# Attention and MoE kernel: PSUM banks re-split between scores and PV, evacuation work moved to ScalarE, expert down-projection weights re-strided, slot-fill DMAs rescheduled

A Trainium2 kernel in raw Bass, reviewed for correctness before it was run.

## The reference

~~~python
import numpy as np
import jax
import jax.numpy as jnp
def _softmax(x, axis=-1):
    return jax.nn.softmax(x, axis=axis)
def _gelu(x):
    return jax.nn.gelu(x, approximate=True)
def _silu(x):
    return jax.nn.silu(x)
def _sigmoid(x):
    return jax.nn.sigmoid(x)
def _layernorm(x, axis=-1, eps=1e-05):
    m = jnp.mean(x, axis=axis, keepdims=True)
    v = jnp.var(x, axis=axis, keepdims=True)
    return (x - m) / jnp.sqrt(v + eps)
def _scatter_add(tgt, idx, src, axis=0):
    return tgt.at[idx].add(src)
def _segment_sum(src, seg, n):
    return jax.ops.segment_sum(src, seg, n)
kernel_name = 'mk_seq_postln_d1_jaxref_r8_093476'
def setup_inputs(seed: int=0):
    np.random.seed(seed)
    _w = jnp.asarray
    def _L0_attn_setup():
        import jax, jax.numpy as jnp
        import numpy as np
        HIDDEN = 256
        HEADS = 16
        HEAD_DIM = HIDDEN // HEADS
        NEG = -10000000000.0
        key = jax.random.key(seed)
        k1, k2, k3 = jax.random.split(key, 3)
        x = jax.random.normal(k1, (2, 256, HIDDEN), dtype=jnp.float32)
        w_qkv = jax.random.normal(k2, (HIDDEN, 3 * HIDDEN), dtype=jnp.float32) / np.sqrt(HIDDEN)
        w_out = jax.random.normal(k3, (HIDDEN, HIDDEN), dtype=jnp.float32) / np.sqrt(HIDDEN)
        return {'x': x, 'w_qkv': w_qkv, 'w_out': w_out}
    _L0_attn_in = _L0_attn_setup()
    def _L0_ffn_setup():
        import jax, jax.numpy as jnp
        import numpy as np
        NUM_EXPERTS = 32
        TOP_K = 4
        HIDDEN = 256
        INTER = 96
        key = jax.random.key(seed)
        k1, k2, k3, k4 = jax.random.split(key, 4)
        hidden_states = jax.random.normal(k1, (4, 64, HIDDEN), dtype=jnp.float32)
        gate = jax.random.normal(k2, (HIDDEN, NUM_EXPERTS), dtype=jnp.float32) * 0.02
        gate_up_proj = jax.random.normal(k3, (NUM_EXPERTS, HIDDEN, 2 * INTER), dtype=jnp.float32) * 0.02
        down_proj = jax.random.normal(k4, (NUM_EXPERTS, INTER, HIDDEN), dtype=jnp.float32) * 0.02
        return {'hidden_states': hidden_states, 'gate': gate, 'gate_up_proj': gate_up_proj, 'down_proj': down_proj}
    _L0_ffn_in = _L0_ffn_setup()
    _d = {'L0_attn_x': _L0_attn_in['x'], 'L0_attn_w_qkv': _L0_attn_in['w_qkv'], 'L0_attn_w_out': _L0_attn_in['w_out'], 'L0_ffn_gate': _L0_ffn_in['gate'], 'L0_ffn_gate_up_proj': _L0_ffn_in['gate_up_proj'], 'L0_ffn_down_proj': _L0_ffn_in['down_proj']}
    _x0 = _d['L0_attn_x']
    _d['L0_attn_x'] = jax.random.normal(jax.random.fold_in(jax.random.key(seed), 1), (4, 512, 256), dtype=_x0.dtype)
    del _x0
    return _d
def reference(L0_attn_x, L0_attn_w_qkv, L0_attn_w_out, L0_ffn_gate, L0_ffn_gate_up_proj, L0_ffn_down_proj):
    def _L0_attn_ref(x, w_qkv, w_out):
        import jax, jax.numpy as jnp
        import numpy as np
        HIDDEN = 256
        HEADS = 16
        HEAD_DIM = HIDDEN // HEADS
        NEG = -10000000000.0
        b, s, _ = x.shape
        qkv = x @ w_qkv
        qkv = qkv.reshape(b, s, 3, HEADS, HEAD_DIM)
        q, k, v = (qkv[:, :, 0], qkv[:, :, 1], qkv[:, :, 2])
        scale = jnp.sqrt(jnp.float32(HEAD_DIM)).astype(x.dtype)
        q = q / scale
        scores = jnp.einsum('bqhd,bkhd->bhqk', q, k)
        causal_mask = jnp.arange(s)[:, None] >= jnp.arange(s)[None, :]
        scores = jnp.where(causal_mask[None, None], scores, NEG)
        attn = jax.nn.softmax(scores, axis=-1)
        out = jnp.einsum('bhqk,bkhd->bqhd', attn, v).reshape(b, s, HIDDEN)
        return out @ w_out
    def _L0_ffn_ref(hidden_states, gate, gate_up_proj, down_proj):
        import jax, jax.numpy as jnp
        import numpy as np
        NUM_EXPERTS = 32
        TOP_K = 4
        HIDDEN = 256
        INTER = 96
        batch_size = hidden_states.shape[0]
        x = hidden_states.reshape(-1, HIDDEN)
        num_tokens = x.shape[0]
        router_logits = jnp.einsum('TD,DE->TE', x, gate)
        routing_weights = jax.nn.softmax(router_logits.astype(jnp.float32), axis=-1)
        top_k_weights, top_k_indices = jax.lax.top_k(routing_weights, TOP_K)
        top_k_weights = top_k_weights / top_k_weights.sum(axis=-1, keepdims=True)
        top_k_weights = top_k_weights.astype(x.dtype)
        router_weights = jnp.zeros((num_tokens, NUM_EXPERTS), dtype=x.dtype)
        token_indices = jnp.broadcast_to(jnp.arange(num_tokens)[:, None], top_k_indices.shape)
        router_weights = router_weights.at[token_indices, top_k_indices].set(top_k_weights)
        gate_up = jnp.einsum('TD,EDF->TEF', x, gate_up_proj)
        g, u = jnp.split(gate_up, 2, axis=-1)
        gated = u * jax.nn.silu(g)
        next_states = jnp.einsum('TEF,EFD->TED', gated, down_proj)
        next_states = (next_states * router_weights[..., None]).sum(axis=1)
        return next_states.reshape(batch_size, -1, HIDDEN)
    x = L0_attn_x
    x = _layernorm(x + _L0_attn_ref(x, L0_attn_w_qkv, L0_attn_w_out), axis=-1)
    x = _layernorm(x + _L0_ffn_ref(x, L0_ffn_gate, L0_ffn_gate_up_proj, L0_ffn_down_proj), axis=-1)
    return x
_drawn_inputs = setup_inputs
def setup_inputs(seed=0):
    import zlib
    import numpy as np
    out = dict(_drawn_inputs(seed))
    spreads = {}
    factors = {'L0_ffn_gate': 8.0, 'L0_ffn_gate_up_proj': 8.0, 'L0_ffn_down_proj': 8.0}
    for name, (base, spread) in spreads.items():
        noise = np.random.default_rng([zlib.crc32(name.encode()), seed]).standard_normal(out[name].shape)
        drawn = base * np.exp(spread * noise) if base else spread * noise
        out[name] = jnp.asarray(drawn.astype(out[name].dtype))
    for name, factor in factors.items():
        out[name] = (out[name] * factor).astype(out[name].dtype)
    return out
~~~

## The kernel before

This version passed the check below.

~~~python
from contextlib import ExitStack
import concourse.bass as bass
from concourse import mybir
ALU = mybir.AluOpType
ACT = mybir.ActivationFunctionType
AX = mybir.AxisListType
F32 = mybir.dt.float32
BF16 = mybir.dt.bfloat16
I32 = mybir.dt.int32
B, S, D = 4, 512, 256
H, HD = 16, 16
NE, FF = 32, 96
NT = B * S // 128
EPS = 1e-5
RG = 3
LAG = 5
NPT = 2
TOPK = 4
TILES = B * S * TOPK // 128 + NE - 1
CAP = B * S + 128
ROW = D + 4
NXG = 14
NY = 6
PADDING = 1 << 20
LN_EXP_SET = 6
class Queue:
    def __init__(self, sem):
        self.sem = sem
        self.count = 0
        self.items = []
        self.seen = {}
    def wait(self, *tickets):
        for t in tickets:
            if t is None:
                continue
            sem, value = t
            if self.seen.get(id(sem), 0) < value:
                self.seen[id(sem)] = value
                self.items.append(lambda e, sem=sem, value=value: e.wait_ge(sem, value))
    def put(self, fn, *tickets):
        self.wait(*tickets)
        self.items.append(fn)
    def do(self, fn, *tickets):
        self.wait(*tickets)
        self.count += 1
        self.items.append(lambda e: fn(e).then_inc(self.sem, 1))
        return (self.sem, self.count)
    def dma(self, fn, lane, *tickets):
        self.wait(*tickets)
        lane.count += 16
        self.items.append(lambda e: fn(e).then_inc(lane.sem, 16))
        return (lane.sem, lane.count)
    def run(self, e):
        for item in self.items:
            item(e)
class Lane:
    def __init__(self, sem):
        self.sem = sem
        self.count = 0
def build(nc, x, w_qkv, w_out, gate, gup, dwn, out):
    ctx = ExitStack()
    with ctx:
        def sb(name, shape, dt):
            return ctx.enter_context(nc.sbuf_tensor(name, shape, dt))
        def sem(name):
            return ctx.enter_context(nc.semaphore(name))
        base = (nc.sbuf_base + 63) // 64 * 64
        region = 159 * 1024
        sb("region", [128, (region + 64) // 4], F32)
        place = [base]
        def at(name, shape, dt):
            n = 2 if dt == BF16 else 4
            for d in shape[1:]:
                n *= d
            t = nc.alloc_sbuf_tensor_at(name, shape, dt, offset=place[0])
            place[0] += (n + 63) // 64 * 64
            assert place[0] <= base + region, (name, place[0] - base)
            return t
        X = sb("X", [128, NT, D], F32)
        GT = sb("GT", [128, 2, NE], F32)
        MX = sb("MX", [128, 2, 8, 4], F32)
        NM = sb("NM", [32, 2, 2, 128], BF16)
        ST = sb("ST", [128, NT, 6], F32)
        MV = sb("MV", [128, NT, 2], F32)
        RS = sb("RS", [128, NT], F32)
        RZ = sb("RZ", [128, NT], F32)
        VE = sb("VE", [128, NT], F32)
        idf = sb("idf", [128, 128], F32)
        idb = sb("idb", [128, 128], BF16)
        mneg = sb("mneg", [128, 128], BF16)
        X1T = sb("X1T", [128, 2, S], F32)
        XP = sb("XP", [128, 2, TOPK, ROW], F32)
        LG = sb("LG", [128, 4, NE], F32)
        T8 = sb("T8", [128, 4, 8], F32)
        IX = sb("IX", [128, 4, 8], mybir.dt.uint32)
        IE = sb("IE", [128, 16], F32)
        OH = sb("OH", [128, 16, NE], F32)
        MB = sb("MB", [128, NT, NE], BF16)
        POS = sb("POS", [128, 4, NE], F32)
        BASE = sb("BASE", [128, 2, NE], F32)
        RF = sb("RF", [128, 16], F32)
        RI = sb("RI", [128, 2, 16], I32)
        EW = sb("EW", [128, 4, TOPK], F32)
        SW = sb("SW", [128, 4], F32)
        DS = sb("DS", [128, NT * TOPK], I32)
        iot = sb("iot", [128, NE], F32)
        jcol = sb("jcol", [128, 1], F32)
        ones = sb("ones", [128, 128], BF16)
        low = sb("low", [128, 128], BF16)
        ui = sb("ui", [NE, 2 * NE], BF16)
        onef = sb("onef", [128, NE], F32)
        pad = sb("pad", [128, ROW], F32)
        NC = sb("NC", [NE, 4], F32)
        NI = sb("NI", [NE, 2], I32)
        NB = sb("NB", [NE, 128], BF16)
        EN = sb("EN", [128, 2 * NE], F32)
        JK = sb("JK", [128, 2, NE], F32)
        TF = sb("TF", [128, 8], F32)
        TI = sb("TI", [128, 4], I32)
        FI = sb("FI", [1, NE], I32)
        DM = sb("DM", [1, 1], F32)
        GU = at("GU", [128, NE * 2 * 2 * FF], F32)
        DN = at("DN", [FF, NE * D], F32)
        XG = at("XG", [128, NXG, ROW], F32)
        XGT = at("XGT", [128, 2, 2, 128], F32)
        SG = at("SG", [128, 2, FF], F32)
        HH = at("HH", [128, 2, FF], F32)
        HT = at("HT", [FF, 2, 128], F32)
        Y = at("Y", [128, NY, D], F32)
        place[0] = base + NE // 2 * 2 * 2 * FF * 4
        PT = at("PT", [128, NPT, 5, 512], F32)
        QS = at("QS", [128, RG, 8, S], BF16)
        KS = at("KS", [128, RG, 8, S], BF16)
        XT = at("XT", [128, 2, 2, S], F32)
        WQ = at("WQ", [128, 2, 3 * D], F32)
        PA = at("PA", [128, 2, 3, 512], BF16)
        RE = at("RE", [128, 2, 512], F32)
        V = at("V", [128, 2, 4, H // 2, 7 * HD], F32)
        AT = at("AT", [128, 2, 2, 512], F32)
        WO = at("WO", [128, 2, D], F32)
        RC = at("RC", [128, 512], F32)
        place[0] = base
        YL = at("YL", [128, NT // 2, 2, TOPK, D], F32)
        PS = ctx.enter_context(nc.psum_tensor("PS", [128, 8, 512], F32))
        SC = nc.dram_tensor("scratch_qk", [2, 3, 256, B * S], BF16)
        XS = nc.dram_tensor("scratch_slots", [NE * CAP + 128, ROW], F32)
        YK = nc.dram_tensor("scratch_y", [B * S * TOPK, D], F32)
        pe, act, dve, pool, sp = (Queue(sem(f"s_{n}")) for n in ("pe", "act", "dve", "pool", "sp"))
        lanes = {}
        def lane(name):
            if name not in lanes:
                lanes[name] = Lane(sem(f"l_{name}"))
            return lanes[name]
        z2 = pool.do(lambda e: e.memset(ones[:, :], 1.0))
        z0 = pool.do(lambda e: e.memset(idf[:, :], 1.0))
        t_idf = pool.do(lambda e: e.affine_select(out=idf[:, :], in_=idf[:, :], compare_op=ALU.is_equal, fill=0.0,
                                                  base=0, pattern=[[1, 128]], channel_multiplier=-1), z0)
        z1 = pool.do(lambda e: e.memset(mneg[:, :], 0.0))
        t_mneg = pool.do(lambda e: e.affine_select(out=mneg[:, :], in_=mneg[:, :], compare_op=ALU.is_ge, fill=-1e30,
                                                   base=0, pattern=[[-1, 128]], channel_multiplier=1), z1)
        t_idb = pool.do(lambda e: e.tensor_copy(idb[:, :], idf[:, :]), t_idf)
        act.put(lambda e: e.add_instruction(mybir.InstLoadActFuncSet(
            name=nc.get_next_instruction_name(), engine=mybir.EngineType.Activation, act_func_set_id=LN_EXP_SET,
            ins=[], outs=[])))
        xr = x.rearrange("b (t p) d -> p (b t) d", p=128)
        t_x = []
        for b in range(B):
            t_x.append(sp.dma(lambda e, b=b: e.dma_start(X[:, 4 * b:4 * b + 4, :], xr[:, 4 * b:4 * b + 4, :]), lane(f"x{b}")))
            if b == 0:
                t_wq = sp.dma(lambda e: e.dma_start(WQ[:, :, :], w_qkv.rearrange("(c p) n -> p c n", p=128)), lane("wq"))
        t_low = pool.do(lambda e: e.affine_select(out=low[:, :], in_=ones[:, :], compare_op=ALU.is_gt, fill=0.0,
                                                  base=0, pattern=[[1, 128]], channel_multiplier=-1), z2)
        z3 = pool.do(lambda e: e.affine_select(out=ui[:, 0:NE], in_=ones[0:NE, 0:NE], compare_op=ALU.is_ge, fill=0.0,
                                               base=0, pattern=[[1, NE]], channel_multiplier=-1), z2)
        t_ui = pool.do(lambda e: e.affine_select(out=ui[:, NE:2 * NE], in_=ones[0:NE, 0:NE], compare_op=ALU.is_equal,
                                                 fill=0.0, base=0, pattern=[[1, NE]], channel_multiplier=-1), z3)
        t_iot = pool.do(lambda e: e.iota(iot[:, :], pattern=[[1, NE]], base=0, channel_multiplier=0,
                                         allow_small_or_imprecise_dtypes=True))
        t_jcol = pool.do(lambda e: e.iota(jcol[:, :], pattern=[[0, 1]], base=0, channel_multiplier=1,
                                          allow_small_or_imprecise_dtypes=True))
        t_ds = pool.do(lambda e: e.iota(DS[:, :], pattern=[[128 * TOPK, NT], [1, TOPK]], base=0,
                                        channel_multiplier=TOPK))
        t_onef = pool.do(lambda e: e.memset(onef[:, :], 1.0))
        z4 = pool.do(lambda e: e.memset(pad[:, :], 0.0))
        t_pad = pool.do(lambda e: e.memset(pad[:, D + 1:D + 2].bitcast(I32), PADDING), z4)
        t_xp0 = pool.do(lambda e: e.memset(XP[:, :, :, D + 2:ROW], 0.0))
        t_base = {-1: dve.do(lambda e: e.tensor_scalar(BASE[:, 1, :], iot[:, :], float(CAP), None, ALU.mult), t_iot)}
        gu4 = GU[:, :].rearrange("p (x c n) -> p x c n", x=NE, c=2)
        def load_gu(a, b, name, *tickets):
            for c in range(2):
                t = sp.dma(lambda e, c=c: e.dma_start(
                    gu4[:, a:b, c, :], gup[a:b, 128 * c:128 * c + 128, :].rearrange("x p n -> p x n")),
                    lane(name), *tickets)
            return t
        for n in range(2):
            t_one = sp.dma(lambda e, n=n: e.dma_start(
                KS[96 + n:97 + n, :, :, :].rearrange("p r h (q c) -> p (r h q) c", c=128),
                ones[0:4 * 8 * RG, :]), lane("one"), z2)
        for o in (1, 2, 3, 5, 6):
            t_v1 = pool.do(lambda e, o=o: e.memset(V[:, :, :, :, HD * o:HD * o + HD], float(o in (2, 6))))
        misc = {"n": 0, 6: None, 7: None}
        def misc_bank():
            misc["n"] += 1
            return 6 + misc["n"] % 2
        flip = {"n": 0}
        def evac(o, i, *tickets, both=False):
            flip["n"] += 1
            if flip["n"] % 2:
                return act.do(lambda e: e.activation(o, i, ACT.Copy), *tickets)
            return dve.do(lambda e: e.tensor_copy(o, i), *tickets)
        t_xt = {}
        xt_free = {}
        def unit_xt(b, c):
            k = misc_bank()
            for q in range(4):
                t = pe.do(lambda e, q=q: e.transpose(PS[:, k, 128 * q:128 * q + 128],
                                                     X[:, 4 * b + q, 128 * c:128 * c + 128], idf[:, :]),
                          misc[k], t_idf, t_x[b])
            misc[k] = t_xt[b, c] = evac(XT[:, b % 2, c, :], PS[:, k, :], t, xt_free.get(b - 2))
        part = {"n": 0, "free": [None, None], "re": [None, None]}
        t_sc = {}
        def unit_qk(b, m):
            k = misc_bank()
            for c in range(2):
                t = pe.do(lambda e, c=c: e.matmul(PS[:, k, :], WQ[:, c, 128 * m:128 * m + 128],
                                                  XT[:, b % 2, c, :], start=(c == 0), stop=(c == 1)),
                          misc[k], t_wq, t_xt[b, c])
            r = part["n"] % 2
            part["n"] += 1
            sc = 0.25 if m < 2 else 1.0
            t1 = act.do(lambda e: e.activation(PA[:, r, 0, :], PS[:, k, :], ACT.Copy, scale=sc), t, part["free"][r])
            t2 = dve.do(lambda e: e.scalar_tensor_tensor(out=RE[:, r, :], in0=PS[:, k, :], scalar=sc,
                                                         in1=PA[:, r, 0, :], op0=ALU.mult, op1=ALU.subtract),
                        t1, part["re"][r])
            misc[k] = t2
            t3 = (pool if b else dve).do(lambda e: e.tensor_copy(PA[:, r, 1, :], RE[:, r, :]), t2, part["free"][r])
            t4 = pool.do(lambda e: e.tensor_tensor(PA[:, r, 2, :], RE[:, r, :], PA[:, r, 1, :], ALU.subtract), t3)
            part["re"][r] = t4
            rows = 128 * (m % 2)
            part["free"][r] = t_sc[b, m] = sp.dma(
                lambda e: e.dma_start(SC[m // 2, :, rows:rows + 128, S * b:S * b + S].rearrange("q f t -> f q t"),
                                      PA[:, r, :, :]), lane(f"sc{r}"), t1, t4)
        t_v = {}
        def unit_v(b, half):
            k = misc_bank()
            for q in range(2):
                tt = 4 * b + 2 * half + q
                for c in range(2):
                    t = pe.do(lambda e, q=q, c=c, tt=tt: e.matmul(
                        PS[:, k, 256 * q:256 * q + 256], XT[:, b % 2, c, 128 * (tt % 4):128 * (tt % 4) + 128],
                        WQ[:, c, 512:768], start=(c == 0), stop=(c == 1)), misc[k], t_wq, t_xt[b, c])
            xt_free[b] = t
            for o in range(2):
                t1 = act.do(lambda e, o=o: e.activation(
                    V[:, b % 2, 2 * half:2 * half + 2, :, 4 * HD * o:4 * HD * o + HD],
                    PS[:, k, :].rearrange("p (q m x d) -> p q m x d", q=2, x=2, d=HD)[:, :, :, o, :],
                    ACT.Copy), t, t_v1, pv_done.get(8 * (b - 1) - 1))
            misc[k] = t_v[b, half] = t1
        KPART = [0, 0, 0, 1, 1, 2]
        QPART = [0, 1, 2, 0, 1, 0]
        t_ld = {}
        st_done = {}
        mx_done = {}
        def load_group(g):
            b, half = g // 2, g % 2
            r = g % RG
            w = [st_done.get(g - RG)]
            for n, (dst, parts, m) in enumerate(((QS, QPART, half), (KS, KPART, 2 + half))):
                for s in range(6):
                    src = SC[n, parts[s], 128 * half:128 * half + 128, S * b:S * b + S]
                    t = sp.dma(lambda e, dst=dst, s=s, src=src: e.dma_start(
                        dst[16 * s:16 * s + 16, r, :, :], src.rearrange("(h d) t -> d h t", d=HD)),
                        lane(f"ld{r}"), t_sc[b, m], *w)
            t_ld[g] = t
        bank_mx = [None, None]
        mx_free = [None, None]
        nmx = {"n": 0}
        def max_unit(i, u):
            g, r = i // 4, (i // 4) % RG
            k = nmx["n"] % 2
            nmx["n"] += 1
            h0 = 2 * (i % 4)
            if u < 2:
                todo = [(h0 + u, 3, 0)]
            elif u < 4:
                todo = [(h0 + u - 2, 2, 0), (h0 + u - 2, 0, 384)]
            else:
                todo = [(h0, 1, 0), (h0 + 1, 1, 256)]
            for h, qt, at in todo:
                n = 128 * (qt + 1)
                pe.put(lambda e, h=h, qt=qt, at=at, n=n: e.matmul(
                    PS[:, k, at:at + n], QS[0:96, r, h, 128 * qt:128 * qt + 128], KS[0:96, r, h, 0:n],
                    start=True, stop=True), bank_mx[k], t_ld[g])
                t = pe.do(lambda e, at=at, n=n: e.matmul(
                    PS[:, k, at + n - 128:at + n], idb[:, :], mneg[:, :], start=False, stop=True,
                    skip_group_check=True), t_idb, t_mneg)
            w = (t, mx_free[g % 2])
            M = MX[:, g % 2, :, :]
            if u < 4:
                for h, qt, at in todo:
                    n = 128 * (qt + 1)
                    t = dve.do(lambda e, h=h, qt=qt, at=at, n=n: e.tensor_reduce(
                        M[:, h, qt:qt + 1], PS[:, k, at:at + n], AX.X, ALU.max), *w)
            else:
                t = dve.do(lambda e: e.tensor_reduce(
                    M[:, h0:h0 + 2, 1], PS[:, k, :].rearrange("p (h n) -> p h n", h=2), AX.X, ALU.max), *w)
            bank_mx[k] = mx_done[g] = t
        nm_free = [None, None]
        t_nm = {}
        def send_max(g):
            r = g % RG
            k = misc_bank()
            t = pe.do(lambda e: e.transpose(PS[0:32, k, 0:128], MX[:, g % 2, :, :].rearrange("p h q -> p (h q)"),
                                            idf[:, :]), misc[k], mx_done[g], t_idf)
            mx_free[g % 2] = t
            t1 = dve.do(lambda e: e.tensor_scalar(NM[:, g % 2, 0, :], PS[0:32, k, 0:128], -1.0, None, ALU.mult),
                        t, nm_free[g % 2])
            t2 = dve.do(lambda e: e.scalar_tensor_tensor(
                out=NM[:, g % 2, 1, :], in0=PS[0:32, k, 0:128], scalar=-1.0, in1=NM[:, g % 2, 0, :],
                op0=ALU.mult, op1=ALU.subtract), t1)
            misc[k] = t2
            for n in range(2):
                t = sp.dma(lambda e, n=n: e.dma_start(
                    QS[96 + n:97 + n, r, :, :].rearrange("p h (q c) -> p (h q) c", c=128),
                    NM[:, g % 2, n, :]), lane(f"nm{g % 2}"), t2, st_done.get(g - RG))
            nm_free[g % 2] = t_nm[g] = t
        bank_st = [None] * 3
        nst = {"n": 0}
        pv_done = {}
        t_p = {}
        def st_unit(p, u):
            g, r, h0 = p // 4, (p // 4) % RG, 2 * (p % 4)
            k = nst["n"] % 3
            nst["n"] += 1
            if u < 2:
                todo = [(h0 + u, 0, 0)]
            elif u < 4:
                todo = [(h0 + u - 2, 1, 0), (h0 + u - 2, 3, 384)]
            else:
                todo = [(h0, 2, 0), (h0 + 1, 2, 256)]
            for h, j, at in todo:
                n = 512 - 128 * j
                t = pe.do(lambda e, h=h, j=j, at=at, n=n: e.matmul(
                    PS[:, 2 + k, at:at + n], KS[0:98, r, h, 128 * j:128 * j + 128], QS[0:98, r, h, 128 * j:512],
                    start=True, stop=True), bank_st[k], t_ld[g], t_nm[g], t_one)
            if u == 4:
                st_done[g] = t
            o = PT[:, p % NPT, u, :]
            t = act.do(lambda e: e.activation(o, PS[:, 2 + k, :], ACT.Exp), t, pv_done.get(p - NPT))
            bank_st[k] = t
            d = o.rearrange("p (a c) -> p a c", c=128)
            d = d[:, 0:1, :] if u < 2 else (d[:, 0:4:3, :] if u < 4 else d[:, 0:4:2, :])
            t_p[p, u] = pool.do(lambda e: e.affine_select(
                out=d, in_=d, compare_op=ALU.is_ge, fill=0.0, base=0,
                pattern=[[0, 1 if u < 2 else 2], [1, 128]], channel_multiplier=-1), t)
        bank_pv = [None]
        rc_free = [None]
        at_done = {}
        at_free = {}
        t_x1 = {}
        PV_SPLIT = [0, 2, 4, 6, 7, 8]
        def pv_unit(p, n):
            b, m = p // 8, p % 8
            todo = []
            for h in range(2):
                todo += [(h, 0, h, 0), (h, 1, 2 + h, 0), (h, 3, 2 + h, 384), (h, 2, 4, 256 * h)]
            todo.sort(key=lambda x: x[2])
            for i in range(PV_SPLIT[n], PV_SPLIT[n + 1]):
                h, j, u, at = todo[i]
                c = 512 - 128 * j
                t = pe.do(lambda e, i=i, h=h, j=j, u=u, at=at, c=c: e.matmul(
                    PS[0:64, 5, 128 * j:512], V[:, b % 2, j, m, 3 * HD * h:3 * HD * h + 4 * HD],
                    PT[:, p % NPT, u, at:at + c], start=(i == 0), stop=True, skip_group_check=(i > 0)),
                    bank_pv[0], t_p[p, u], t_v[b, j // 2], t_v1)
            if n < 4:
                return
            pv_done[p] = t
            q = 32 * (m % 4)
            o = AT[:, b % 2, m // 4, :]
            t1 = dve.do(lambda e: e.tensor_copy(o[q:q + 32, :], PS[0:32, 5, :]), t, at_free.get(b - 2))
            t2 = dve.do(lambda e: e.tensor_copy(RC[q:q + 32, :], PS[32:64, 5, :]), t, rc_free[0])
            bank_pv[0] = t2
            if m % 4 == 3:
                for s in range(2):
                    c = slice(256 * s, 256 * s + 256)
                    t = dve.do(lambda e, c=c: e.reciprocal(RC[:, c], RC[:, c]), t2)
                    at_done[b, s] = rc_free[0] = dve.do(lambda e, c=c: e.tensor_tensor(o[:, c], o[:, c], RC[:, c],
                                                                                       ALU.mult), t, t1)
        norm = {}
        def normalise(a, t):
            s = a
            for q in range(2):
                t1 = dve.do(lambda e, q=q: e.bn_stats(ST[:, s + q, :], X[:, a + q, :]), t)
            for q in range(2):
                t2 = dve.do(lambda e, q=q: e.bn_aggr(MV[:, s + q, :], ST[:, s + q, :]), t1)
            ve, y = VE[:, s:s + 2], RS[:, s:s + 2]
            t = dve.do(lambda e: e.tensor_scalar(ve, MV[:, s:s + 2, 1], EPS, None, ALU.add), t2)
            t = act.do(lambda e: e.activation(y, ve, ACT.Ln), t)
            norm[a] = act.do(lambda e: e.activation(y, y, ACT.Exp, scale=-0.5), t)
        def normalise_end(a):
            s = a
            ve, y, z = VE[:, s:s + 2], RS[:, s:s + 2], RZ[:, s:s + 2]
            t = dve.do(lambda e: e.scalar_tensor_tensor(out=z, in0=y, scalar=-0.5, in1=ve, op0=ALU.mult,
                                                        op1=ALU.mult), norm[a])
            t = dve.do(lambda e: e.tensor_tensor(z, z, y, ALU.mult), t)
            t = dve.do(lambda e: e.scalar_tensor_tensor(out=y, in0=z, scalar=1.5, in1=y, op0=ALU.add,
                                                        op1=ALU.mult), t)
            t = dve.do(lambda e: e.scalar_tensor_tensor(out=z, in0=MV[:, s:s + 2, 0], scalar=-1.0, in1=y,
                                                        op0=ALU.mult, op1=ALU.mult), t)
            return [act.do(lambda e, q=q: e.activation(X[:, a + q, :], X[:, a + q, :], ACT.Identity,
                                                       bias=RZ[:, s + q:s + q + 1], scale=RS[:, s + q:s + q + 1]), t)
                    for q in range(2)]
        def unit_proj(b, half):
            k = misc_bank()
            for q in range(2):
                tt = 2 * half + q
                for c in range(2):
                    t = pe.do(lambda e, q=q, c=c, tt=tt: e.matmul(
                        PS[:, k, 256 * q:256 * q + 256], AT[:, b % 2, c, 128 * tt:128 * tt + 128], WO[:, c, :],
                        start=(c == 0), stop=(c == 1)), misc[k], t_wo, at_done[b, half])
            if half == 1:
                at_free[b] = t
            a = 4 * b + 2 * half
            xx = X[:, a:a + 2, :].rearrange("p t d -> p (t d)")
            t = dve.do(lambda e: e.tensor_tensor(xx, PS[:, k, :], xx, ALU.add), t)
            misc[k] = t
            normalise(a, t)
            if half == 1:
                for a in (4 * b, 4 * b + 2):
                    t_x1[a], t_x1[a + 1] = normalise_end(a)
        t_x1t = {}
        x1t_free = {}
        lists = {"free": [None, None], "ri": [None, None]}
        row_done = {}
        rows_ready = {}
        def unit_x1t(b, c):
            k = misc_bank()
            for q in range(4):
                t = pe.do(lambda e, q=q: e.transpose(
                    PS[:, k, 128 * q:128 * q + 128], X[:, 4 * b + q, 128 * c:128 * c + 128], idf[:, :]),
                    misc[k], t_x1[4 * b + q])
            misc[k] = t_x1t[b, c] = evac(X1T[:, c, :], PS[:, k, :], t, x1t_free.get(b - 1))
        def unit_route(b):
            k = misc_bank()
            for q in range(4):
                for c in range(2):
                    t = pe.do(lambda e, q=q, c=c: e.matmul(
                        PS[:, k, NE * q:NE * q + NE], X1T[:, c, 128 * q:128 * q + 128], GT[:, c, :],
                        start=(c == 0), stop=(c == 1)), misc[k], t_x1t[b, c], t_gt)
            x1t_free[b] = t
            t = dve.do(lambda e: e.tensor_copy(LG[:, :, :].rearrange("p q n -> p (q n)"), PS[:, k, 0:4 * NE]), t)
            misc[k] = t
            for q in range(4):
                t1 = dve.do(lambda e, q=q: e.max(T8[:, q, :], LG[:, q, :]), t)
            for q in range(4):
                t2 = dve.do(lambda e, q=q: e.max_index(IX[:, q, :], T8[:, q, :], LG[:, q, :]), t1)
            t = dve.do(lambda e: e.tensor_tensor(EW[:, :, :], T8[:, :, 0:TOPK],
                                                 T8[:, :, 0:1].broadcast_to([128, 4, TOPK]), ALU.subtract), t1)
            t_e = act.do(lambda e: e.activation(EW[:, :, :], EW[:, :, :], ACT.Exp), t)
            t = dve.do(lambda e: e.tensor_copy(IE[:, :].rearrange("p (q k) -> p q k", k=TOPK), IX[:, :, 0:TOPK]), t2)
            t_oh = dve.do(lambda e: e.tensor_tensor(
                OH[:, :, :], iot[:, :].unsqueeze(1).broadcast_to([128, 16, NE]),
                IE[:, :].unsqueeze(2).broadcast_to([128, 16, NE]), ALU.is_equal), t, t_iot)
            def chosen(e):
                with nc.allow_low_precision(reason="sums of 0 and at most one 1"):
                    return e.tensor_reduce(MB[:, 4 * b:4 * b + 4, :],
                                           OH[:, :, :].rearrange("p (q k) x -> p q x k", k=TOPK), AX.X, ALU.add)
            t = dve.do(chosen, t_oh)
            k2 = misc_bank()
            for q in range(5):
                for p in range(min(q + 1, 4)):
                    w = low if p == q else ones
                    t3 = pe.do(lambda e, q=q, p=p, w=w: e.matmul(
                        PS[:, k2, NE * q:NE * q + NE], w[:, :], MB[:, 4 * b + p, :], start=(p == 0),
                        stop=(p == min(q, 3))), misc[k2], t, t_low)
            t_s = dve.do(lambda e: e.tensor_reduce(SW[:, :], EW[:, :, :], AX.X, ALU.add), t_e)
            t_s = dve.do(lambda e: e.reciprocal(SW[:, :], SW[:, :]), t_s)
            t = dve.do(lambda e: e.tensor_tensor(
                POS[:, :, :], PS[:, k2, 0:4 * NE].rearrange("p (q n) -> p q n", q=4),
                BASE[:, (b + 1) % 2, :].unsqueeze(1).broadcast_to([128, 4, NE]), ALU.add), t3, t_base[b - 1])
            misc[k2] = t_base[b] = dve.do(lambda e: e.tensor_tensor(
                BASE[:, b % 2, :], PS[:, k2, 4 * NE:5 * NE], BASE[:, (b + 1) % 2, :], ALU.add), t3)
            if b == B - 1:
                lists["fi"] = dve.do(lambda e: e.tensor_copy(FI[:, :], BASE[0:1, (B - 1) % 2, :]), t_base[b])
            t = dve.do(lambda e: e.tensor_tensor(
                OH[:, :, :].rearrange("p (q k) x -> p q k x", k=TOPK),
                OH[:, :, :].rearrange("p (q k) x -> p q k x", k=TOPK),
                POS[:, :, :].unsqueeze(2).broadcast_to([128, 4, TOPK, NE]), ALU.mult), t)
            t = dve.do(lambda e: e.tensor_reduce(RF[:, :], OH[:, :, :], AX.X, ALU.add), t)
            t_row = dve.do(lambda e: e.tensor_copy(RI[:, b % 2, :], RF[:, :]), t, lists["ri"][b % 2])
            row_done[b] = (t_s, t_row)
        def unit_rows(b, q, part):
            t_s, t_row = row_done[b]
            r = q % 2
            tt = 4 * b + q
            if part == 0:
                t4 = act.do(lambda e, r=r, tt=tt: e.activation(
                    XP[:, r, :, 0:D], X[:, tt, :].unsqueeze(1).broadcast_to([128, TOPK, D]), ACT.Copy),
                    t_x1[tt], lists["free"][r])
                t5 = dve.do(lambda e, r=r, q=q: e.tensor_scalar(
                    XP[:, r, :, D:D + 1], EW[:, q, :].unsqueeze(2), SW[:, q:q + 1], None, ALU.mult),
                    t_s, lists["free"][r])
                t6 = pool.do(lambda e, r=r, tt=tt: e.tensor_copy(
                    XP[:, r, :, D + 1:D + 2].bitcast(I32), DS[:, TOPK * tt:TOPK * tt + TOPK].unsqueeze(2)),
                    t_ds, lists["free"][r])
                rows_ready[b, q] = (t4, t5, t6, t_row, t_xp0)
            for n in (2 * part, 2 * part + 1):
                t = pool.dma(lambda e, r=r, n=n, q=q: e.indirect_dma_start(
                    out=XS[:, :], out_offset=bass.IndirectOffsetOnAxis(
                        ap=RI[:, b % 2, TOPK * q + n:TOPK * q + n + 1], axis=0),
                    in_=XP[:, r, n, :], in_offset=None), lane(f"xs{r}"), *rows_ready[b, q])
            if part == 1:
                lists["free"][r] = lists["ri"][b % 2] = t
        later = []
        rows = []
        start = {}
        for b in range(B):
            todo = [lambda b=b, c=c: unit_xt(b, c) for c in range(2)]
            todo += [lambda b=b, m=m: unit_qk(b, m) for m in (0, 2, 1, 3)]
            vs = [lambda b=b, v=v: unit_v(b, v) for v in range(2)]
            if b < 1:
                for f in todo + vs:
                    f()
                    if b == 0 and len(t_sc) == 2 and 0 not in t_ld:
                        load_group(0)
                if b == 0:
                    load_group(1)
            else:
                start[max(8 * b - 12, 0)] = todo
                start[8 * b - 1] = vs
        t_wo = sp.dma(lambda e: e.dma_start(WO[:, :, :], w_out.rearrange("(c p) n -> p c n", p=128)), lane("wo"))
        t_gt = sp.dma(lambda e: e.dma_start(GT[:, :, :], gate.rearrange("(c p) n -> p c n", p=128)), lane("gt"))
        t_fill0 = sp.dma(lambda e: e.dma_start(XS[NE * CAP:NE * CAP + 128, :], pad[:, :]), lane("fill0"), t_pad)
        n_pairs = 8 * B
        for i in range(n_pairs + LAG + 1):
            if i == 10:
                t_gu = [load_gu(0, NE // 2, "gu0")]
            later += start.get(i, [])
            if i % 4 == 0 and 0 < i // 4 <= n_pairs // 4:
                send_max(i // 4 - 1)
            if i >= 4 and (i + 3) % 4 == 0 and 2 <= (i + 3) // 4 < 2 * B:
                load_group((i + 3) // 4)
            for u in range(5):
                if i < n_pairs:
                    max_unit(i, u)
                if 0 <= i - LAG < n_pairs:
                    st_unit(i - LAG, u)
                if 0 <= i - LAG - 1 < n_pairs:
                    pv_unit(i - LAG - 1, u)
                if later and u in (1, 3):
                    later.pop(0)()
                elif rows and u in (0, 2) and (i - LAG - 1) % 8 < 7 and (i - LAG - 1) // 8 - 1 in row_done:
                    rows.pop(0)()
            if i - LAG - 1 >= 0 and (i - LAG - 1) % 8 == 7:
                b = (i - LAG - 1) // 8
                later += [lambda b=b, v=v: unit_proj(b, v) for v in range(2)]
                later += [lambda b=b, c=c: unit_x1t(b, c) for c in range(2)]
                later += [lambda b=b: unit_route(b)]
                if b < B - 1:
                    rows += [lambda b=b, q=q, n=n: unit_rows(b, q, n) for q in range(4) for n in range(2)]
        for f in later:
            f()
        bank = {0: bank_mx[0], 1: bank_mx[1], 2: bank_st[0], 3: bank_st[1], 4: bank_st[2], 5: bank_pv[0],
                6: misc[6], 7: misc[7]}
        last = (bank_mx[0], bank_mx[1], bank_st[0], bank_st[1], bank_st[2], bank_pv[0])
        t_end = pv_done[n_pairs - 1]
        t_st = st_done[2 * B - 1]
        t_dn = []
        for n in range(4):
            t_dn.append(sp.dma(lambda e, n=n: e.dma_start(
                DN[:, 8 * n * D:8 * n * D + 8 * D].rearrange("p (x n) -> p x n", x=8),
                dwn[8 * n:8 * n + 8].rearrange("x p n -> p x n")), lane(f"dn{n}"), t_end, t_st))
        t_gu.append(load_gu(NE // 2, NE, "gu1", t_end, t_st))
        t_fill = {}
        def fill(x):
            def go(e):
                v = e.value_load(FI[0:1, x:x + 1], min_val=0, max_val=NE * CAP - 128)
                return e.dma_start(XS[bass.ds(v, 128), :], pad[:, :])
            q = act if x % 3 == 2 else sp
            t_fill[x] = q.dma(go, lane(f"fill{x % 16}"), lists["fi"], t_pad, t_fill.get(x - 16))
        for q in range(2):
            for n in range(2):
                unit_rows(B - 1, q, n)
        for x in range(NE):
            fill(x)
        act.do(lambda e: e.activation(DM[:, :], idf[0:1, 0:1], ACT.Silu), t_idf)
        k = misc_bank()
        for tt in range(NT):
            t = pe.do(lambda e, tt=tt: e.matmul(PS[0:NE, k, 0:1], MB[:, tt, :], ones[:, 0:1], start=(tt == 0),
                                                stop=(tt == NT - 1)), misc[k], t_base[B - 1])
        t = dve.do(lambda e: e.tensor_scalar(NI[:, 0:1], PS[0:NE, k, 0:1], 127.0, None, ALU.add), t)
        misc[k] = t
        t = dve.do(lambda e: e.tensor_scalar(NI[:, 1:2], NI[:, 0:1], 7, None, ALU.logical_shift_right), t)
        t = dve.do(lambda e: e.tensor_copy(NC[:, 0:1], NI[:, 1:2]), t)
        t = dve.do(lambda e: e.tensor_scalar(NB[:, :], ones[0:NE, :], NC[:, 0:1], None, ALU.mult), t, t_ui)
        k = misc_bank()
        t = pe.do(lambda e: e.matmul(PS[:, k, 0:2 * NE], NB[:, :], ui[:, :], start=True, stop=True), misc[k], t, t_ui)
        t = dve.do(lambda e: e.tensor_copy(EN[:, :], PS[:, k, 0:2 * NE]), t)
        misc[k] = t
        t = dve.do(lambda e: e.scalar_tensor_tensor(out=JK[:, 0, :], in0=EN[:, 0:NE], scalar=jcol[:, 0:1],
                                                    in1=onef[:, :], op0=ALU.is_le, op1=ALU.mult,
                                                    accum_out=TF[:, 0:1]), t, t_jcol, t_onef)
        t = dve.do(lambda e: e.scalar_tensor_tensor(out=JK[:, 1, :], in0=EN[:, 0:NE], scalar=jcol[:, 0:1],
                                                    in1=EN[:, NE:2 * NE], op0=ALU.is_le, op1=ALU.mult,
                                                    accum_out=TF[:, 1:2]), t)
        t = dve.do(lambda e: e.tensor_tensor(TF[:, 2:3], jcol[:, :], TF[:, 1:2], ALU.subtract), t)
        t = dve.do(lambda e: e.tensor_scalar(TF[:, 3:4], TF[:, 0:1], float(NE), 128.0, ALU.is_lt, ALU.mult), t)
        t = dve.do(lambda e: e.tensor_tensor(TF[:, 2:3], TF[:, 2:3], TF[:, 3:4], ALU.mult), t)
        t = dve.do(lambda e: e.scalar_tensor_tensor(out=TF[:, 4:5], in0=TF[:, 0:1], scalar=float(CAP),
                                                    in1=TF[:, 2:3], op0=ALU.mult, op1=ALU.add), t)
        t = dve.do(lambda e: e.tensor_scalar(TF[:, 5:6], TF[:, 0:1], float(NE - 1), float(4 * FF), ALU.min,
                                             ALU.mult), t)
        t = dve.do(lambda e: e.tensor_scalar(TF[:, 6:7], TF[:, 0:1], float(NE - 1), float(D), ALU.min, ALU.mult), t)
        t_ti = dve.do(lambda e: e.tensor_copy(TI[:, 0:3], TF[:, 4:7]), t)
        for q in range(2, 4):
            for n in range(2):
                unit_rows(B - 1, q, n)
        t_lists = lists["free"]
        t_xg, xg_free, y_free = {}, {}, {}
        def load_tile(j):
            def go(e):
                v = e.value_load(TI[j:j + 1, 0:1], min_val=0, max_val=NE * CAP)
                return e.dma_start(XG[:, j % NXG, :], XS[bass.ds(v, 128), :])
            t_xg[j] = sp.dma(go, lane(f"xg{j % NXG}"), t_ti, t_fill0, *t_lists,
                             *[t_fill[x] for x in range(min(j + 1, NE))], xg_free.get(j - NXG), t_end, t_st)
        sv = {}
        def stage_a(j):
            k = j % 2
            for c in range(2):
                t = pe.do(lambda e, c=c: e.transpose(PS[:, k, 128 * c:128 * c + 128],
                                                     XG[:, j % NXG, 128 * c:128 * c + 128], idf[:, :]),
                          bank[k], t_xg[j], *last)
            bank[k] = sv["xgt", j] = dve.do(lambda e: e.tensor_copy(
                XGT[:, j % 2, :, :].rearrange("p c n -> p (c n)"), PS[:, k, 0:256]), t, sv.get(("gu", j - 2)))
        def offsets(j):
            def go(e):
                sv["r", j] = e.value_load(TI[j:j + 1, 1:2], min_val=0, max_val=(NE - 1) * 4 * FF)
                sv["s", j] = e.value_load(TI[j:j + 1, 2:3], min_val=0, max_val=(NE - 1) * D)
            return go
        def stage_b(j):
            k = 2 + j % 2
            for c in range(2):
                t = pe.do(lambda e, c=c: e.matmul(PS[:, k, 0:2 * FF], XGT[:, j % 2, c, :],
                                                  GU[:, bass.ds(sv["r", j] + 2 * FF * c, 2 * FF)], start=(c == 0),
                                                  stop=(c == 1)), bank[k], sv["xgt", j], *t_gu)
            sv["gu", j] = t
            if j + 1 < TILES:
                pe.put(offsets(j + 1))
            t = act.do(lambda e: e.activation(SG[:, j % 2, :], PS[:, k, 0:FF], ACT.Silu), t, sv.get(("h", j - 2)))
            bank[k] = sv["h", j] = dve.do(lambda e: e.scalar_tensor_tensor(
                out=HH[:, j % 2, :], in0=PS[:, k, FF:2 * FF], scalar=XG[:, j % NXG, D:D + 1],
                in1=SG[:, j % 2, :], op0=ALU.mult, op1=ALU.mult), t, sv.get(("hh", j - 2)))
        def stage_c(j):
            k = 4 + j % 2
            sv["hh", j] = t = pe.do(lambda e: e.transpose(PS[0:FF, k, 0:128], HH[:, j % 2, :], idf[:, :]),
                                    bank[k], sv["h", j])
            bank[k] = sv["ht", j] = act.do(lambda e: e.activation(HT[:, j % 2, :], PS[0:FF, k, 0:128], ACT.Copy),
                                           t, sv.get(("dn", j - 2)))
        def stage_d(j):
            k = 6 + j % 2
            t = pe.do(lambda e: e.matmul(PS[:, k, 0:D], HT[:, j % 2, :], DN[:, bass.ds(sv["s", j], D)],
                                         start=True, stop=True), bank[k], sv["ht", j], *t_dn)
            sv["dn", j] = t
            o, i = Y[:, j % NY, :], PS[:, k, 0:D]
            bank[k] = t = act.do(lambda e: e.activation(o, i, ACT.Copy), t, y_free.get(j - NY))
            sv["y", j] = xg_free[j] = y_free[j] = pool.dma(lambda e: e.indirect_dma_start(
                out=YK[:, :], out_offset=bass.IndirectOffsetOnAxis(
                    ap=XG[:, j % NXG, D + 1:D + 2].bitcast(I32), axis=0),
                in_=Y[:, j % NY, :], in_offset=None, bounds_check=B * S * TOPK - 1, oob_is_err=False),
                lane(f"y{j % NY}"), t)
        for j in range(NXG):
            load_tile(j)
        bank[6], bank[7] = misc[6], misc[7]
        pe.put(offsets(0), t_ti)
        for i in range(TILES + 3):
            if i < TILES:
                stage_a(i)
            if 0 <= i - 1 < TILES:
                stage_b(i - 1)
            if 0 <= i - 2 < TILES:
                stage_c(i - 2)
            if 0 <= i - 3:
                stage_d(i - 3)
                if i - 3 + NXG < TILES:
                    load_tile(i - 3 + NXG)
        act.put(lambda e: e.add_instruction(mybir.InstLoadActFuncSet(
            name=nc.get_next_instruction_name(), engine=mybir.EngineType.Activation, act_func_set_id=LN_EXP_SET,
            ins=[], outs=[])))
        t_y = [y_free[j] for j in range(TILES - NY, TILES)]
        outr = out.rearrange("b (t p) d -> p (b t) d", p=128)
        ykr = YK[:, :].rearrange("(t p k) d -> p t k d", p=128, k=TOPK)
        t_yl = {}
        for a in range(0, NT, 2):
            for q in range(2):
                t_yl[a] = sp.dma(lambda e, a=a, q=q: e.dma_start(YL[:, a // 2, q, :, :], ykr[:, a + q, :, :]),
                                 lane(f"yl{a // 2}"), *t_y)
        def finish(a):
            r, t = a // 2, t_yl[a]
            y = YL[:, r, :, :, :]
            t0 = pool.do(lambda e: e.tensor_tensor(y[:, 1, 0:2, :], y[:, 1, 0:2, :], y[:, 1, 2:4, :], ALU.add), t)
            t1 = dve.do(lambda e: e.tensor_tensor(y[:, 0, 0:2, :], y[:, 0, 0:2, :], y[:, 0, 2:4, :], ALU.add), t)
            t1 = dve.do(lambda e: e.tensor_tensor(y[:, :, 0, :], y[:, :, 0, :], y[:, :, 1, :], ALU.add), t0, t1)
            t = dve.do(lambda e: e.tensor_tensor(X[:, a:a + 2, :], X[:, a:a + 2, :], y[:, :, 0, :],
                                                          ALU.add), t1, t_x1[a], t_x1[a + 1])
            normalise(a, t)
        def store(a):
            _, t = normalise_end(a)
            return sp.dma(lambda e: e.dma_start(outr[:, a:a + 2, :], X[:, a:a + 2, :]), lane("out"), t)
        for a in range(0, NT, 2):
            finish(a)
            if a:
                store(a - 2)
        sp.wait(store(NT - 2))
        block = ctx.enter_context(nc.Block())
        @block.sync
        def _(e):
            sp.run(e)
        @block.tensor
        def _(e):
            pe.run(e)
        @block.scalar
        def _(e):
            act.run(e)
        @block.vector
        def _(e):
            dve.run(e)
        @block.gpsimd
        def _(e):
            pool.run(e)
_INS = ['L0_attn_x', 'L0_attn_w_qkv', 'L0_attn_w_out', 'L0_ffn_gate', 'L0_ffn_gate_up_proj', 'L0_ffn_down_proj']
def kernel(**inputs):
    import numpy as _np
    import concourse.bacc as _bacc
    from concourse import mybir as _mybir
    from concourse.bass_utils import run_bass_kernel_spmd as _run
    nc = _bacc.Bacc("TRN2", target_bir_lowering=False, num_devices=1)
    arrays, args = {}, []
    for name in _INS:
        a = _np.ascontiguousarray(inputs[name])
        arrays[f"in_{name}_dram"] = a
        args.append(nc.dram_tensor(f"in_{name}_dram", a.shape, _mybir.dt.from_np(a.dtype), kind="ExternalInput").ap())
    args.append(nc.dram_tensor("out_0_dram", (B, S, D), F32, kind="ExternalOutput").ap())
    build(nc, *args)
    r = _run(nc, [arrays], core_ids=[0])
    return r.results[0]["out_0_dram"]
~~~

## The change

The change takes one PSUM bank from the score units and gives it to PV, so consecutive head pairs alternate between banks 4 and 5. ScalarE takes over the copy of the softmax denominators and the middle bf16 split of Q/K. The down-projection weights get the same 384-element pitch per expert as the gate/up weights, so TensorE loads one offset per tile instead of two. Each padding fill gets its own semaphore, and the fills are spread over the SP and Activation queues so that early tile loads are not held behind late fills.

~~~diff
--- before.py
+++ after.py
@@ -119,9 +119,9 @@
         TI = sb("TI", [128, 4], I32)
         FI = sb("FI", [1, NE], I32)
         DM = sb("DM", [1, 1], F32)
         GU = at("GU", [128, NE * 2 * 2 * FF], F32)
-        DN = at("DN", [FF, NE * D], F32)
+        DN = at("DN", [FF, NE * 4 * FF], F32)
         XG = at("XG", [128, NXG, ROW], F32)
         XGT = at("XGT", [128, 2, 2, 128], F32)
         SG = at("SG", [128, 2, FF], F32)
         HH = at("HH", [128, 2, FF], F32)
@@ -232,9 +232,9 @@
             t2 = dve.do(lambda e: e.scalar_tensor_tensor(out=RE[:, r, :], in0=PS[:, k, :], scalar=sc,
                                                          in1=PA[:, r, 0, :], op0=ALU.mult, op1=ALU.subtract),
                         t1, part["re"][r])
             misc[k] = t2
-            t3 = (pool if b else dve).do(lambda e: e.tensor_copy(PA[:, r, 1, :], RE[:, r, :]), t2, part["free"][r])
+            t3 = act.do(lambda e: e.activation(PA[:, r, 1, :], RE[:, r, :], ACT.Copy), t2, part["free"][r])
             t4 = pool.do(lambda e: e.tensor_tensor(PA[:, r, 2, :], RE[:, r, :], PA[:, r, 1, :], ALU.subtract), t3)
             part["re"][r] = t4
             rows = 128 * (m % 2)
             part["free"][r] = t_sc[b, m] = sp.dma(
@@ -323,15 +323,15 @@
                 t = sp.dma(lambda e, n=n: e.dma_start(
                     QS[96 + n:97 + n, r, :, :].rearrange("p h (q c) -> p (h q) c", c=128),
                     NM[:, g % 2, n, :]), lane(f"nm{g % 2}"), t2, st_done.get(g - RG))
             nm_free[g % 2] = t_nm[g] = t
-        bank_st = [None] * 3
+        bank_st = [None] * 2
         nst = {"n": 0}
         pv_done = {}
         t_p = {}
         def st_unit(p, u):
             g, r, h0 = p // 4, (p // 4) % RG, 2 * (p % 4)
-            k = nst["n"] % 3
+            k = nst["n"] % 2
             nst["n"] += 1
             if u < 2:
                 todo = [(h0 + u, 0, 0)]
             elif u < 4:
@@ -352,9 +352,9 @@
             d = d[:, 0:1, :] if u < 2 else (d[:, 0:4:3, :] if u < 4 else d[:, 0:4:2, :])
             t_p[p, u] = pool.do(lambda e: e.affine_select(
                 out=d, in_=d, compare_op=ALU.is_ge, fill=0.0, base=0,
                 pattern=[[0, 1 if u < 2 else 2], [1, 128]], channel_multiplier=-1), t)
-        bank_pv = [None]
+        bank_pv = [(), ()]
         rc_free = [None]
         at_done = {}
         at_free = {}
         t_x1 = {}
@@ -368,19 +368,19 @@
             for i in range(PV_SPLIT[n], PV_SPLIT[n + 1]):
                 h, j, u, at = todo[i]
                 c = 512 - 128 * j
                 t = pe.do(lambda e, i=i, h=h, j=j, u=u, at=at, c=c: e.matmul(
-                    PS[0:64, 5, 128 * j:512], V[:, b % 2, j, m, 3 * HD * h:3 * HD * h + 4 * HD],
+                    PS[0:64, 4 + p % 2, 128 * j:512], V[:, b % 2, j, m, 3 * HD * h:3 * HD * h + 4 * HD],
                     PT[:, p % NPT, u, at:at + c], start=(i == 0), stop=True, skip_group_check=(i > 0)),
-                    bank_pv[0], t_p[p, u], t_v[b, j // 2], t_v1)
+                    *bank_pv[p % 2], t_p[p, u], t_v[b, j // 2], t_v1)
             if n < 4:
                 return
             pv_done[p] = t
             q = 32 * (m % 4)
             o = AT[:, b % 2, m // 4, :]
-            t1 = dve.do(lambda e: e.tensor_copy(o[q:q + 32, :], PS[0:32, 5, :]), t, at_free.get(b - 2))
-            t2 = dve.do(lambda e: e.tensor_copy(RC[q:q + 32, :], PS[32:64, 5, :]), t, rc_free[0])
-            bank_pv[0] = t2
+            t1 = dve.do(lambda e: e.tensor_copy(o[q:q + 32, :], PS[0:32, 4 + p % 2, :]), t, at_free.get(b - 2))
+            t2 = act.do(lambda e: e.activation(RC[q:q + 32, :], PS[32:64, 4 + p % 2, :], ACT.Copy), t, rc_free[0])
+            bank_pv[p % 2] = (t1, t2)
             if m % 4 == 3:
                 for s in range(2):
                     c = slice(256 * s, 256 * s + 256)
                     t = dve.do(lambda e, c=c: e.reciprocal(RC[:, c], RC[:, c]), t2)
@@ -529,9 +529,9 @@
                 start[max(8 * b - 12, 0)] = todo
                 start[8 * b - 1] = vs
         t_wo = sp.dma(lambda e: e.dma_start(WO[:, :, :], w_out.rearrange("(c p) n -> p c n", p=128)), lane("wo"))
         t_gt = sp.dma(lambda e: e.dma_start(GT[:, :, :], gate.rearrange("(c p) n -> p c n", p=128)), lane("gt"))
-        t_fill0 = sp.dma(lambda e: e.dma_start(XS[NE * CAP:NE * CAP + 128, :], pad[:, :]), lane("fill0"), t_pad)
+        t_fill0 = sp.dma(lambda e: e.dma_start(XS[NE * CAP:NE * CAP + 128, :], pad[:, :]), lane("dummy"), t_pad)
         n_pairs = 8 * B
         for i in range(n_pairs + LAG + 1):
             if i == 10:
                 t_gu = [load_gu(0, NE // 2, "gu0")]
@@ -559,32 +559,31 @@
                 if b < B - 1:
                     rows += [lambda b=b, q=q, n=n: unit_rows(b, q, n) for q in range(4) for n in range(2)]
         for f in later:
             f()
-        bank = {0: bank_mx[0], 1: bank_mx[1], 2: bank_st[0], 3: bank_st[1], 4: bank_st[2], 5: bank_pv[0],
+        bank = {0: bank_mx[0], 1: bank_mx[1], 2: bank_st[0], 3: bank_st[1], 4: None, 5: None,
                 6: misc[6], 7: misc[7]}
-        last = (bank_mx[0], bank_mx[1], bank_st[0], bank_st[1], bank_st[2], bank_pv[0])
+        last = (bank_mx[0], bank_mx[1], bank_st[0], bank_st[1], *bank_pv[0], *bank_pv[1])
         t_end = pv_done[n_pairs - 1]
         t_st = st_done[2 * B - 1]
         t_dn = []
         for n in range(4):
             t_dn.append(sp.dma(lambda e, n=n: e.dma_start(
-                DN[:, 8 * n * D:8 * n * D + 8 * D].rearrange("p (x n) -> p x n", x=8),
+                DN[:, :].rearrange("p (x n) -> p x n", x=NE)[:, 8 * n:8 * n + 8, 0:D],
                 dwn[8 * n:8 * n + 8].rearrange("x p n -> p x n")), lane(f"dn{n}"), t_end, t_st))
         t_gu.append(load_gu(NE // 2, NE, "gu1", t_end, t_st))
         t_fill = {}
         def fill(x):
             def go(e):
                 v = e.value_load(FI[0:1, x:x + 1], min_val=0, max_val=NE * CAP - 128)
                 return e.dma_start(XS[bass.ds(v, 128), :], pad[:, :])
-            q = act if x % 3 == 2 else sp
-            t_fill[x] = q.dma(go, lane(f"fill{x % 16}"), lists["fi"], t_pad, t_fill.get(x - 16))
+            q = act if 18 <= x < 27 else sp
+            t_fill[x] = q.dma(go, lane(f"fill{x}"), lists["fi"], t_pad)
         for q in range(2):
             for n in range(2):
                 unit_rows(B - 1, q, n)
-        for x in range(NE):
+        for x in range(22):
             fill(x)
-        act.do(lambda e: e.activation(DM[:, :], idf[0:1, 0:1], ACT.Silu), t_idf)
         k = misc_bank()
         for tt in range(NT):
             t = pe.do(lambda e, tt=tt: e.matmul(PS[0:NE, k, 0:1], MB[:, tt, :], ones[:, 0:1], start=(tt == 0),
                                                 stop=(tt == NT - 1)), misc[k], t_base[B - 1])
@@ -609,13 +608,15 @@
         t = dve.do(lambda e: e.scalar_tensor_tensor(out=TF[:, 4:5], in0=TF[:, 0:1], scalar=float(CAP),
                                                     in1=TF[:, 2:3], op0=ALU.mult, op1=ALU.add), t)
         t = dve.do(lambda e: e.tensor_scalar(TF[:, 5:6], TF[:, 0:1], float(NE - 1), float(4 * FF), ALU.min,
                                              ALU.mult), t)
-        t = dve.do(lambda e: e.tensor_scalar(TF[:, 6:7], TF[:, 0:1], float(NE - 1), float(D), ALU.min, ALU.mult), t)
-        t_ti = dve.do(lambda e: e.tensor_copy(TI[:, 0:3], TF[:, 4:7]), t)
+        t_ti = dve.do(lambda e: e.tensor_copy(TI[:, 0:2], TF[:, 4:6]), t)
         for q in range(2, 4):
             for n in range(2):
                 unit_rows(B - 1, q, n)
+            for x in range(22, 24) if q == 2 else range(24, 27):
+                fill(x)
+        act.do(lambda e: e.activation(DM[:, :], idf[0:1, 0:1], ACT.Silu), t_idf)
         t_lists = lists["free"]
         t_xg, xg_free, y_free = {}, {}, {}
         def load_tile(j):
             def go(e):
@@ -634,9 +635,8 @@
                 XGT[:, j % 2, :, :].rearrange("p c n -> p (c n)"), PS[:, k, 0:256]), t, sv.get(("gu", j - 2)))
         def offsets(j):
             def go(e):
                 sv["r", j] = e.value_load(TI[j:j + 1, 1:2], min_val=0, max_val=(NE - 1) * 4 * FF)
-                sv["s", j] = e.value_load(TI[j:j + 1, 2:3], min_val=0, max_val=(NE - 1) * D)
             return go
         def stage_b(j):
             k = 2 + j % 2
             for c in range(2):
@@ -657,9 +657,9 @@
             bank[k] = sv["ht", j] = act.do(lambda e: e.activation(HT[:, j % 2, :], PS[0:FF, k, 0:128], ACT.Copy),
                                            t, sv.get(("dn", j - 2)))
         def stage_d(j):
             k = 6 + j % 2
-            t = pe.do(lambda e: e.matmul(PS[:, k, 0:D], HT[:, j % 2, :], DN[:, bass.ds(sv["s", j], D)],
+            t = pe.do(lambda e: e.matmul(PS[:, k, 0:D], HT[:, j % 2, :], DN[:, bass.ds(sv["r", j], D)],
                                          start=True, stop=True), bank[k], sv["ht", j], *t_dn)
             sv["dn", j] = t
             o, i = Y[:, j % NY, :], PS[:, k, 0:D]
             bank[k] = t = act.do(lambda e: e.activation(o, i, ACT.Copy), t, y_free.get(j - NY))
@@ -669,8 +669,10 @@
                 in_=Y[:, j % NY, :], in_offset=None, bounds_check=B * S * TOPK - 1, oob_is_err=False),
                 lane(f"y{j % NY}"), t)
         for j in range(NXG):
             load_tile(j)
+            if j % 2 and j // 2 < 5:
+                fill(27 + j // 2)
         bank[6], bank[7] = misc[6], misc[7]
         pe.put(offsets(0), t_ti)
         for i in range(TILES + 3):
             if i < TILES:
~~~

## The check

The check is the build for the chip, then a run in the instruction-level simulator with its race detector on. The run must end, and the outputs must be finite and agree with the reference within bounds. The ways it can end:

A. it passes
B. a data race: two accesses to the same memory (SBUF, PSUM or DRAM) that nothing orders, a PSUM bank conflict among them
C. a semaphore race: a wait that different increments can meet, or an increment or clear that is not ordered with a wait and can change what the wait sees
D. deadlock or hang: instructions wait on each other for ever, whether the build finds the cycle, the simulator stops, or the run times out
E. NaN or inf turns up in an output or on the way
F. wrong values: finite, but they differ from the reference by more than the check allows
G. a read of memory that was never written or still holds another tile's data, or an access out of bounds
H. the build refuses the kernel: no space, an operand or instruction that the hardware rules do not allow, or a check of the builder such as low-precision accumulation
I. the chip stops the program with an error

## The review, before the run

**SBUF placement (largest side effect).** `DN = at("DN", [FF, NE * 4 * FF], F32)` grows from 32768 to 49152 bytes per partition, so everything after it moves.
- The expert layout ends at 49152+49152+14592+2048+768+768+1024+6144 = 123648, and `region` is 162816. The attention layout still ends at 159744.
- New aliases: DN (49152–98304) covers most of QS, all of KS and part of XT. XG (98304–112896) covers XT, WQ and PA. XGT covers PA and RE; SG, HH and HT lie in RE; Y (117504–123648) covers RE and the first part of `V[:, 0]`.
- XT, WQ, QS, KS and V are read only by PE. DN and XG loads wait `t_end, t_st`, and PE counts in order.
- PA is read by the `sc{r}` DMAs. Groups 6 and 7 wait `t_sc[3, m]` for all four m on SP, and XG loads follow on that queue.
- RE is read by ACT `t3` and Pool `t4`. The sc DMA waits `t4`, and `t4` waits `t3`. XGT, SG, HH, HT and Y writes follow PE work that waited `t_xg`, so they are ordered.
- Y lies only over V slot 0, last read for b=2. Its ACT write waits on a later PE matmul.
- YL (65536 bytes) still lies over GU and DN and waits `*t_y`.

**PV banks.** `bank_pv[p % 2] = (t1, t2)` holds both readers, and PE waits `*bank_pv[p % 2]` before reuse at p+2. The first matmul (i=0, j=0) has `start` over all 512 columns and partitions 0–63, so it clears the right bits in either bank.

**Two engines in one PSUM bank.** This deserves the least trust. DVE reads `PS[0:32, 4 + p % 2, :]` while ACT may read `PS[32:64, 4 + p % 2, :]`, with nothing ordering them. They are in different 32-partition quadrants. The Trainium skill's PSUM page says that is clean, with collisions arising per bank and quadrant. Only a checker ignoring partitions would object.

**RC.** ACT now writes it and waits `rc_free[0]`. The reciprocal waits `t2`, an ACT count that covers all four quadrant writes. The multiply that consumes RC sets `rc_free[0]`.

**Scores.** Two banks, each guarded by its Exp ticket. In the expert phase `4: None, 5: None` is safe because PE waits `*last` in `stage_a(0)`, and `last` holds all four PV tickets.

**Fills.** The first loop issues x = 0–21, the next 22–26, and j = 1, 3, 5, 7, 9 issue 27–31, so all 32 are issued once.
- Initial `load_tile(j)` needs `t_fill[0..j]` with j ≤ 13, so no key is missing. Tiles from 14 up are queued after every fill.
- Each `fill{x}` semaphore gets one increment of 16. `dummy` no longer shares with fill 0. Semaphores total about 90.
- Fills still write rows after the expert's count, disjoint from the scatters. Loads unordered with later fills already existed.

**Offsets.** r = 384·expert indexes both tensors. The maximum for DN is 11904+256 = 12160, under 12288. The DN DMA fills columns 0:256 of each 384 block, exactly what `bass.ds(sv["r", j], D)` reads, and the gaps are unread. `TI[:, 0:2]` still holds the row start and r. At most four r values are live on PE, fewer registers than with s.

**Deadlock.** Every wait names a ticket issued earlier in Python order, including ACT `t3` on DVE `t2`, and each queue is in order, so no cycle can form.

**Numerics.** ACT Copy to bf16 replaces a DVE/Pool copy, and the remainder is still computed from the stored value. Copy is in every table set. The Silu preload moves later, but no Exp or Ln lies between it and the explicit table reload.

Chances: A 0.84, B 0.07, C 0.01, D 0.01, E 0.01, F 0.02, G 0.01, H 0.02, I 0.01.
Forecast: A

## The result

The version passed the check.

## Which parts matter

Each of these was run through the same check:

- the change without its part at lines 123 to 236 (from `DN = at("DN", [FF, NE * D], F32)`) of the kernel before: was refused by the build ("IndexError: For AP AP { tensor: Py(0x7ff96b53c9a0), offset: Int(0), ap: BoxedI64Pairs([[8192, 96], [1, 8192]]), const_val: None, runtime_checks: RuntimeChecks(None), dep_tracking_offset: None }, index DynSlice(start=RuntimeValue(val=RegisterHandle(name="PE_tmp_load_TI_3916", engine=PE), min_val=0, max_val=11904, guaranteed_mod_val=0, out_of_modulus=1), size=256, step=1), with start_max=11904, for dimension 1 is out of range [0, 8192). This range may be overly conservative - you can refine it with nc.s_assert_within/ge/le() /   line 722, in _: pe.run(e) /")
- the change without its part at lines 372 to 533 (from `PS[0:64, 5, 128 * j:512], V[:, b % 2, j, m, 3 * HD * h:3 * HD * h + 4 `) of the kernel before: was refused by the build ("ValueError: not enough values to unpack (expected 2, got 0) /   line 549, in build: pv_unit(i - LAG - 1, u) /   line 371, in pv_unit: t = pe.do(lambda e, i=i, h=h, j=j, u=u, at=at, c=c: e.matmul(")

## Why

The full version built, ran to the end, and the race detector reported nothing that failed it. The two runs with a part left out were both refused by the build. They show which edits depend on each other, and they say nothing about ordering on the engines.

**One offset for two weight tensors.** `DN[:, bass.ds(sv["r", j], D)]` now uses the 384-element pitch of GU. The largest r is 31 × 384 = 11904, and 11904 + 256 = 12160 lies inside the new width `NE * 4 * FF` = 12288. The weight DMA fills `[:, 8 * n:8 * n + 8, 0:D]` of the same pitch, so the slice read is the slice written. With the old width of 8192 the build stopped with "for dimension 1 is out of range [0, 8192)". If the DMA kept the old pitch of 256 while the reads used 384, every expert but 0 would get another expert's, mixed or unwritten columns (not run).

**PV evacuation on two engines.** In the earlier kernel both copies out of bank 5 were on DVE, so `bank_pv[0] = t2` also covered t1. Now `t1` is on DVE and `t2` on ACT, and neither count implies the other. `bank_pv[p % 2] = (t1, t2)` keeps both, and PE waits `*bank_pv[p % 2]` before it uses the bank again two pairs later. Keeping only t2 would leave the DVE read without a ticket of its own (not run).

The initial value `(), ()` fits only the starred wait. With the old matmul text restored, `Queue.wait` met an empty tuple and the build ended with "not enough values to unpack (expected 2, got 0)".

**RC.** ACT writes a quarter of RC for each pair after waiting `rc_free[0]`, the DVE multiply that last read RC. The reciprocal waits the fourth ACT ticket. ACT's count rises in queue order, so that ticket covers the other three quarters.

**The split on ACT.** `t3` waits DVE's `t2` and `part["free"][r]`. Pool's `t4` waits `t3`, so `part["re"][r] = t4` protects RE from the next overwrite for both readers. The third part is still the remainder after the stored bf16 value, so the numbers keep their meaning.

**Moved aliases.** The larger DN pushes XG to bytes 98304–112896 of the region, over XT, WQ and PA. XT and WQ are read by PE, and XG loads wait `t_end, t_st`. PA is read by the `sc` DMAs. SP has already waited their last tickets in the loads of groups 6 and 7, and the XG loads follow on SP.

**Banks in the expert phase.** `4: None, 5: None` is safe because the first `stage_a` puts `*last` on PE, and `last` holds both tickets of both PV banks.

**Fills.** All 32 are issued once: 0–21, then 22–26, then 27–31 after tile loads 1, 3, 5, 7 and 9. Each has its own semaphore with one increment of 16. Keeping 16 lanes while dropping `t_fill.get(x - 16)` would have put two transfers that nothing orders on one counter (not run).

**Not settled.** Tile j waits fills 0 to j. That includes its own expert's fill if every earlier expert has at least one tile; the code does not enforce it, and the earlier kernel had the same condition. The pass does not show whether the DVE and ACT reads of one PV bank ever overlapped in time. No timing is shown, so any gain in speed is open.

## On a chip

The code lets DVE and ACT read one PSUM bank at the same time, in partitions 0–31 and 32–63. The Trainium skill's PSUM page reports such pairs in different quadrants as clean on trn2, but this kernel was not run on a chip. Nothing shown gives its speed there.

## The review in hindsight

The forecast was right. What decided it was treating the move of one PV copy to ACT as the riskiest place and closing both of its hazards: for PE's reuse of the bank both tickets are held in `bank_pv[p % 2] = (t1, t2)`, and for the DVE and ACT pair the two reads fall in different quadrants. The largest offset 11904 and the slice of 256 in its arithmetic are also the start_max and size in the build's message for the old DN width.

There is one real gap. The line "Loads unordered with later fills already existed" appeals to the earlier kernel instead of closing the question. The full argument is that each expert's rows lie in their own block of `CAP`, and tile j belongs to an expert no higher than j as long as no earlier expert is empty. That last condition depends on the inputs and went unstated.

## What to carry to other kernels

When one of two reads of a buffer moves to another engine, check every place that kept only the later ticket: it stood for both because both were on one in-order queue, and that reason is gone. When two tensors come to share one dynamic offset, check the allocated width, the pitch of the load and the largest offset plus the slice size together. When transfers are put in flight together and each is waited for separately, give each its own semaphore: the Trainium skill's DMA page reports that with a shared one, a later transfer's increments can satisfy an earlier transfer's wait.
